# A change to a kernel

A Trainium2 kernel in raw Bass. Each change is traced through the code before it is run; then its result is given, and at the end why.

## The inputs

From the reference program:

~~~python
kernel_name = 'mk_hybrid_d2_jaxref_r8_120c12'
~~~

The reference program's inputs, by name, type and shape:

~~~text
L0_attn_a_x: float32 [16, 256, 128]
L0_attn_a_conv1_w: float32 [512, 1, 5]
L0_attn_a_conv1_b: float32 [512]
L0_attn_a_conv2_w: float32 [128, 4, 5]
L0_attn_a_conv2_b: float32 [128]
L0_attn_a_ln0_g: float32 [128]
L0_attn_a_ln0_b: float32 [128]
L0_attn_a_Wq: float32 [4, 128, 128]
L0_attn_a_bq: float32 [4, 128]
L0_attn_a_Wk: float32 [4, 128, 128]
L0_attn_a_bk: float32 [4, 128]
L0_attn_a_Wv: float32 [4, 128, 128]
L0_attn_a_bv: float32 [4, 128]
L0_attn_a_lnA_g: float32 [4, 128]
L0_attn_a_lnA_b: float32 [4, 128]
L0_attn_a_W1: float32 [128, 512]
L0_attn_a_b1: float32 [512]
L0_attn_a_W2: float32 [512, 128]
L0_attn_a_b2: float32 [128]
L0_attn_a_ln2_g: float32 [128]
L0_attn_a_ln2_b: float32 [128]
L0_attn_b_w_qkv: float32 [384, 128]
L0_attn_b_w_proj: float32 [128, 128]
L0_ffn_router_w: float32 [8, 128]
L0_ffn_router_b: float32 [8]
L0_ffn_expert_w: float32 [8, 128, 128]
L0_ffn_expert_b: float32 [8, 128]
L1_attn_a_Wqkv: float32 [128, 384]
L1_attn_a_bqkv: float32 [384]
L1_attn_a_Wo: float32 [128, 128]
L1_attn_a_bo: float32 [128]
L1_attn_b_Wqkv: float32 [384, 128]
L1_attn_b_bqkv: float32 [384]
L1_attn_b_Wo: float32 [128, 128]
L1_attn_b_bo: float32 [128]
L1_attn_b_wq: float32 [8]
L1_attn_b_wk: float32 [8]
L1_ffn_gamma: float32 [128]
L1_ffn_beta: float32 [128]
L1_ffn_Wr: float32 [128, 8]
L1_ffn_br: float32 [8]
L1_ffn_W1: float32 [8, 128, 512]
L1_ffn_b1: float32 [8, 512]
L1_ffn_W2: float32 [8, 512, 128]
L1_ffn_b2: float32 [8, 128]
~~~

## The kernel

This version passes the check below. Parts that the changes do not touch are left out, as marked.

~~~python
from collections import namedtuple
from contextlib import ExitStack
import numpy as np
import concourse.bass as bass
from concourse import mybir
F32 = mybir.dt.float32
BF16 = mybir.dt.bfloat16
U32 = mybir.dt.uint32
I32 = mybir.dt.int32
ALU = mybir.AluOpType
ACT = mybir.ActivationFunctionType
AX = mybir.AxisListType
P = 128
# ... lines 14 to 16 left out
C = 128
NH = 16
HD = C // NH
# ... lines 20 to 25 left out
FJ = FF // P
E = 8
# ... lines 28 to 32 left out
HALF = B * NT // PARTS
SLOTS = 2 * P
# ... lines 35 to 38 left out
GR = 4
GROUPS = HALF // GR
def semaphores(nc, ctx, prefix, names):
    sems = {n: nc.alloc_semaphore(f"{prefix}_{n}") for n in names.split()}
    def clear():
        nc.clear_and_free_semaphores(list(sems.values()))
        nc.all_engine_barrier()
    ctx.callback(clear)
    return sems
def finished(eng, sem, n):
    if isinstance(n, int) and n < 0:
        return
    eng.wait_ge(sem, n + 1)
# ... lines 52 to 56 left out
def turn(nc, out, in_, ident):
    return nc.tensor.matmul(out, lhsT=in_, rhs=ident, start=True, stop=True, is_transpose=True)
def spread(ap, n):
    return ap.unsqueeze(len(ap.shape)).broadcast_to([*ap.shape, n])
# ... lines 61 to 63 left out
    U = 2
    steps = B // U
    M2 = N // 2
# ... lines 67 to 74 left out
    RING = 3
# ... lines 76 to 78 left out
        def sb(name, shape, dt=F32):
            return ctx.enter_context(nc.sbuf_tensor("cv_" + name, shape, dt))
# ... lines 81 to 83 left out
        w1 = sb("w1", [P, NG, P])
        v2 = sb("v2", [P, NG * 3 * NT])
        m2 = sb("m2", [P, GC])
        w2 = sb("w2", [P, NG, 3, RW])
# ... lines 88 to 103 left out
        HT, ident, PS = g["HT"], g["ident"], g["PS"]
        shelf = [nc.dram_tensor(f"turned{k}", (C, NT * SPAN), F32, kind="Internal").ap() for k in range(2)]
        kept = [t.rearrange("(g c) (t x) -> c g t x", c=GC, t=NT) for t in shelf]
        block = ctx.enter_context(nc.Block())
# ... lines 108 to 120 left out
        def _(sp):
            xd = g["x_dram"].rearrange("b (m p) c -> m b p c", p=NT)
            sp.dma_start(xp[:, 0:2 * U], xd[:, 0:2 * U]).then_inc(s["x_first"], 16)
            for dst, src in g["first_loads"]:
                sp.dma_start(dst, src).then_inc(s["w"], 16)
            for dst, src in weights:
                sp.dma_start(dst, src).then_inc(s["w"], 16)
            for q in range(1, 4):
                sp.dma_start(xp[:, 4 * q:4 * q + 4], xd[:, 4 * q:4 * q + 4]).then_inc(s["x_rest"], 16)
            for i in range(steps):
                sp.wait_ge(s["rT"], i + 1)
                if i >= 2:
                    sp.wait_ge(s[f"im{(i - 2) % RING}"], 16 * SH * ((i - 2) // RING + 1))
                sp.dma_start(shelf[i % 2], rT[:, i % 2].rearrange("c t x -> c (t x)")).then_inc(s["kept"], 16)
                sp.wait_ge(s["kept"], 16 * (i + 1))
                if i >= RING:
                    sp.wait_ge(s["cy"], SETS * (i - RING + 1))
                for k in range(SH):
                    at, par = divmod(k, NT)
                    sp.dma_start(im[GC * k:GC * (k + 1), i % RING, :, 0:SPAN - 2],
                                 kept[i % 2][:, :, par, at:at + SPAN - 2]).then_inc(s[f"im{i % RING}"], 16)
                if i == 1:
                    for dst, src in g["loads"]:
                        sp.dma_start(dst, src).then_inc(s["later"], 16)
            sp.wait_ge(s["later"], 16 * len(g["loads"]))
# ... lines 146 to 357 left out
def linear_phase(nc, g):
    U = 4
    K = B * L
    with ExitStack() as ctx:
        s = semaphores(nc, ctx, "la", "zero pkv pq kv q k qs ks kcs ksum kmean km kvm kvbd kv2 kv2s den dens z qc qsn out yz y "
                                      "stats mv ve nm rstd shift un unt h blank late rows")
        def sb(name, shape, dt=F32):
            return ctx.enter_context(nc.sbuf_tensor("la_" + name, shape, dt))
# ... lines 366 to 391 left out
        HT, ident, PS = g["HT"], g["ident"], g["PS"]
        A = [PS[:, 2 * u, :] for u in range(U)]
        D = [PS[:, 2 * u + 1, :] for u in range(U)]
        block = ctx.enter_context(nc.Block())
# ... lines 396 to 404 left out
        def _(sp):
            xd = g["x_dram"].rearrange("b (h p) c -> p b h c", p=P)
            sp.dma_start(g["X"][:, :, :, :], xd).then_inc(s["late"], 16)
            for dst, src in g["late_loads"]:
                sp.dma_start(dst, src).then_inc(s["late"], 16)
            sp.wait_ge(s["blank"], 1)
            for u in range(PARTS):
                rows = g["xs"][u].rearrange("(k p f) c -> k p (f c)", p=P, f=SLOTS // P)
                for k in range(TILES):
                    sp.dma_start(rows[k], blank[:, :]).then_inc(s["rows"], 16)
            sp.wait_ge(s["late"], 16 * (len(g["late_loads"]) + 1))
            sp.wait_ge(s["rows"], 16 * PARTS * TILES)
# ... lines 417 to 641 left out
def ffn_phase(nc, g):
    U = 2
    steps = B // U
    with ExitStack() as ctx:
        s = semaphores(nc, ctx, "ff", "zero fixed tick atick h0 up gl down y yt stats mv vareps rstd un ug ub x")
        def sb(name, shape, dt=F32):
            return ctx.enter_context(nc.sbuf_tensor("ff_" + name, shape, dt))
# ... lines 649 to 658 left out
        X, HT, ident, PS = g["X"], g["HT"], g["ident"], g["PS"]
# ... lines 660 to 666 left out
        block = ctx.enter_context(nc.Block())
# ... lines 668 to 676 left out
        def _(pool):
            pool.memset(half[:, :, :], -0.5).then_inc(s["zero"], 1)
            pool.memset(eps[:, :, :], LN_EPS_A).then_inc(s["zero"], 1)
            pool.wait_ge(s["zero"], 2)
            pool.memset(g["parts"][:, :, :, :, :, :], 0.0).then_inc(s["fixed"], 1)
            pool.memset(g["va"][:, :, :, :, HD:], 1.0).then_inc(s["fixed"], 1)
            pool.wait_ge(s["fixed"], 2)
            pool.memset(g["parts"][:, :, :, 1, :, 3 * HD:3 * HD + 2], 1.0).then_inc(s["fixed"], 1)
            def step(i, par, next1, next2):
                pool.wait_ge(s["mv"], i + 1)
                pool.tensor_tensor(ve[:, :, :], mv[:, :, :, 1], eps[:, :, :], ALU.add).then_inc(s["vareps"], 1)
                pool.wait_ge(s["vareps"], i + 1)
                pool.tensor_tensor(rstd[:, :, :], ve[:, :, :], half[:, :, :], ALU.pow).then_inc(s["rstd"], 1)
                all_un = un[:, :, :, :].rearrange("p u h c -> p (u h) c")
                pool.wait_ge(s["un"], i + 1)
                pool.tensor_tensor(all_un, all_un, gain, ALU.mult).then_inc(s["ug"], 1)
            rounds(pool, step)
# ... lines 694 to 723 left out
        def _(pe):
            def first(i, par, u):
                pe.wait_ge(s["h0"], i * U + u + 1)
                finished(pe, s["gl"], (i - 1) * U + u)
                for j in range(FJ):
                    last = pe.matmul(up[u][:, j, :], lhsT=g["W1"][:, j * P:(j + 1) * P], rhs=h[:, par, u, :],
                                     start=True, stop=True)
                last.then_inc(s["up"], 1)
            def second(i, par, u):
                pe.wait_ge(s["gl"], i * U + u + 1)
                for j in range(FJ):
                    last = pe.matmul(D[u][:, 0:N], lhsT=g["W2"][:, j, :], rhs=gl[:, par, u, j, :],
                                     start=(j == 0), stop=(j == FJ - 1))
                last.then_inc(s["down"], 1)
            def step(i, par, next1, next2):
                for u in range(U):
                    if next1:
                        first(i + 1, 1 - par, u)
                    second(i, par, u)
                finished(pe, s["un"], i - 1)
                for u in range(U):
                    pe.wait_ge(s["y"], i * U + u + 1)
                    for t in range(NT):
                        last = turn(nc, T[u][:, t * P:(t + 1) * P], y[:, u, t * P:(t + 1) * P], ident[:, :])
                    last.then_inc(s["yt"], 1)
            for u in range(U):
                first(0, 0, u)
            rounds(pe, step)
        @block.scalar
        def _(act):
            act.preload_act_table_set("gelu_and_others")
            act.activation(g["identb"][:, :], ident[:, :], ACT.Copy)
            act.activation(g["trib"][:, :], g["tri"][:, 0, 0:P], ACT.Copy)
            def load(i, par):
                held(act, s["y"], (i - 1) * U - 1, s["atick"])
                for u in range(U):
                    act.activation(h[:, par, u, :], hv[:, i, u, :], ACT.Copy).then_inc(s["h0"], 1)
            def hidden(i, par):
                for u in range(U):
                    act.wait_ge(s["up"], i * U + u + 1)
                    for j in range(FJ):
                        last = act.activation(gl[:, par, u, j, :], up[u][:, j, :], ACT.Gelu, bias=g["b1"][:, j:j + 1])
                    last.then_inc(s["gl"], 1)
            def step(i, par, next1, next2):
                if next1:
                    hidden(i + 1, 1 - par)
                if next2:
                    load(i + 2, par)
            load(0, 0)
            load(1, 1)
            hidden(0, 0)
            rounds(act, step)
def moe0_phase(nc, g, name):
    U = 2
    steps = B // U
    EB = E // 2
# ... lines 780 to 782 left out
    with ExitStack() as ctx:
        s = semaphores(nc, ctx, name, "zero tick stats mv vareps rstd nm shift r rt rT lg lgb mx d eq rank best hot sum ex w ws wst "
                                      "wsT bias bx acc all side ptick part added")
        def sb(nm, shape, dt=F32):
            return ctx.enter_context(nc.sbuf_tensor(name + nm, shape, dt))
# ... lines 788 to 805 left out
        X, ident, PS = g["X"], g["ident"], g["PS"]
# ... lines 807 to 811 left out
        block = ctx.enter_context(nc.Block())
# ... lines 813 to 896 left out
                v.tensor_tensor(ht, ht, first, ALU.mult).then_inc(s["rank"], 1)
                beside(10)
                v.wait_ge(s["rank"], i + 1)
                v.tensor_reduce(mt, ht, AX.X, ALU.max).then_inc(s["best"], 1)
# ... lines 901 to 910 left out
                v.tensor_tensor(ht, ht, spread(wt, E), ALU.mult).then_inc(s["ws"], 1)
# ... lines 912 to 1007 left out
        def _(act):
            def prepare_r(i):
                finished(act, s["rt"], i - 1)
                act.wait_ge(s["shift"], i + 1)
                for u in range(U):
                    for h in range(NT):
                        last = act.activation(r[:, u, h, :], xv[:, i, u, h, :], ACT.Identity, bias=shift[:, u, h:h + 1],
                                              scale=rstd[:, u, h:h + 1])
# ... lines 1016 to 1036 left out
            def weigh(i, par, h):
                for u in range(U):
                    act.wait_ge(s["all"], ((i * NT + h) * 2 + 1) * U + u + 1)
                    for e in range(EB):
                        act.activation(side[:, par, e, u, h, :], Y[u][:, 1, e * C:(e + 1) * C], ACT.Copy,
                                       scale=hot[:, par, u, h, EB + e:EB + e + 1]).then_inc(s["side"], 1)
            def step(i, par, ahead):
                act.wait_ge(s["ws"], i + 1)
# ... lines 1045 to 1050 left out
                if ahead:
                    prepare_wsT(i + 1)
# ... lines 1053 to 1062 stand in the diff
    KEYED = 3 * HD
    ROWS = KEYED + (2 if keep_max else 0)
    HN = NH // 2
    PAIRS = NH // 2
    normed = norm_eps is not None
    if keep_max:
        AHEAD0, AHEAD1, AHEAD2 = 4, 3, 2
        NSB, EXPS = 3, 1
# ... lines 1071 to 1082 left out
    else:
        AHEAD0, AHEAD1, AHEAD2 = 3, 2, 1
        NSB, EXPS = 4, 2
# ... lines 1086 to 1098 left out
    with ExitStack() as ctx:
# ... lines 1100 to 1106 stand in the diff
        eps = sb("eps", [P, NT])
# ... lines 1108 to 1133 left out
        X, ident, PS = g["X"], g["ident"], g["PS"]
        parts, va, identb, trib = g["parts"], g["va"], g["identb"], g["trib"]
        wqkv, wo = g[name + "_wqkv"], g[name + "_wo"]
        SB = [PS[:, i, :] for i in range(NSB)]
        if keep_max:
            MB = PS[:, 3:5, :]
            OB, M0, M1 = PS[:, 5, :], PS[:, 6, :], PS[:, 7, :]
            bank_qkv, bank_k, bank_q = (M1, M0), M1, M0
# ... lines 1142 to 1147 stand in the diff
        def lane(h):
            return RW * (h % S)
# ... lines 1150 to 1159 stand in the diff
                pool.tensor_tensor(ve[:, :], mv[:, :, 1], eps[:, :], ALU.add).then_inc(s["vareps"], 1)
# ... lines 1161 to 1302 left out
        def _(v):
# ... lines 1304 to 1462 left out
            def route_step(b, h):
# ... lines 1464 to 1473 left out
                if b == LAST_UNIT + 1:
                    if h == 13:
                        route.count(v, 0)
                    if h == 15:
# ... lines 1478 to 1488 stand in the diff
                    take_q(0)
# ... lines 1490 to 1496 left out
                if b == 1 and not keep_max:
# ... lines 1498 to 1503 stand in the diff
                    if j == 0:
# ... lines 1505 to 1521 left out
        def _(pe):
# ... lines 1523 to 1566 left out
            def scores(b, j):
# ... lines 1568 to 1573 left out
                for t in range(NT):
                    lo = t * P if causal else 0
                    at = N if t else 0
                    for h in (2 * j, 2 * j + 1):
# ... lines 1578 to 1581 left out
                        if t == NT - 1:
# ... lines 1583 to 1588 stand in the diff
                    pe.wait_ge(s["oT0"], b + 1)
# ... lines 1590 to 1686 left out
            def step_plain(b):
                for h in range(NH):
# ... lines 1689 to 1722 left out
                    if h == AT["proj"] and b:
# ... lines 1724 to 1729 stand in the diff
                prepare_qkv(0, 1)
# ... lines 1731 to 1752 left out
            else:
# ... lines 1754 to 1763 stand in the diff
                prepare_qkv(1, 1)
# ... lines 1765 to 1772 left out
        def _(act):
# ... lines 1774 to 1792 left out
            def exps(b, h):
                act.wait_ge(s["sc"], b * NH + h + EXPS)
                finished(act, s["pv"], (b * NH + h - RING) // S * S + S - 1)
                if EXPS == 1:
                    act.activation(prob[:, h % RING, 0:n_prob], SB[(b * NH + h) % NSB][:, 0:n_prob], ACT.Exp,
                                   scale=scale).then_inc(s["exp"], 1)
# ... lines 1799 to 1860 left out
                prepare_rT(1)
# ... lines 1862 to 1870 stand in the diff
        return ctx.enter_context(nc.sbuf_tensor(name + nm, shape, dt))
    half = sb("half", [P, GR])
    plus = sb("plus", [P, GR])
    minus = sb("minus", [P, GR])
    eps = sb("eps", [P, GR])
# ... lines 1876 to 1888 left out
    nT = sb("nT", [P, 2, GR * P])
    lg = sb("lg", [P, HALF, E])
# ... lines 1891 to 1897 stand in the diff
    ca = sb("ca", [P, 8 + HALF, E], BF16)
    cb = sb("cb", [P, 8 + HALF, E], BF16)
    gt = sb("gt", [P, E, MOST])
# ... lines 1901 to 1906 left out
    pf = sb("pf", [P, 2, HALF])
# ... lines 1908 to 1920 stand in the diff
    def clear(pool):
# ... lines 1922 to 1926 left out
        for t in (ab, ca, cb):
# ... lines 1928 to 1936 stand in the diff
    def stats(v, i):
        for t in range(i * GR, (i + 1) * GR):
            last = v.bn_stats(st[:, t // HALF, t % HALF, :], xg[:, t, :])
        last.then_inc(s["stats"], 1)
    def aggr(v, i):
        v.wait_ge(s["stats"], i + 1)
# ... lines 1943 to 1945 left out
    def root(pool, i, step):
# ... lines 1947 to 1970 left out
    def scaled(act, i, side):
        u, _ = part(i)
# ... lines 1973 to 1980 left out
        u, _ = part(i)
# ... lines 1982 to 2011 left out
    def choose(v, u, part):
# ... lines 2013 to 2027 left out
        if part == 2:
            v.wait_ge(s["q2"], u + 1)
            finished(v, s["p1"], u - 1)
            v.tensor_tensor(h1[:, :, :], pr[:, :, :], spread(s1[:, u, :], E), ALU.is_equal).then_inc(s["eq"], 1)
            v.wait_ge(s["eq"], u + 1)
            v.tensor_tensor(h1[:, :, :], h1[:, :, :], first, ALU.mult).then_inc(s["rank1"], 1)
            v.wait_ge(s["rank1"], u + 1)
            v.tensor_reduce(mx[:, :], h1[:, :, :], AX.X, ALU.max).then_inc(s["best"], 1)
            v.wait_ge(s["best"], u + 1)
# ... lines 2037 to 2049 stand in the diff
            v.tensor_reduce(mx[:, :], h2[:, :, :], AX.X, ALU.max).then_inc(s["best2"], 1)
            v.wait_ge(s["best2"], u + 1)
            v.tensor_tensor(h2[:, :, :], h2[:, :, :], spread(mx[:, :], E), ALU.is_equal).then_inc(s["hot2"], 1)
            v.wait_ge(s["hot2"], u + 1)
            finished(v, s["rank"], u - 1)
# ... lines 2055 to 2061 stand in the diff
        v.wait_ge(s["zero"], 9)
        v.tensor_tensor(ca[:, 8:, :], ab[:, 8:, :], ab[:, 7:7 + HALF, :], ALU.add).then_inc(s["c1"], 1)
        v.wait_ge(s["c1"], u + 1)
        v.tensor_tensor(cb[:, 8:, :], ca[:, 8:, :], ca[:, 6:6 + HALF, :], ALU.add).then_inc(s["c2"], 1)
        v.wait_ge(s["c2"], u + 1)
# ... lines 2067 to 2073 stand in the diff
        pe.wait_ge(s["c8"], u + 1)
        finished(pe, s["rb"], u - 1)
        pe.matmul(M[:, 0:HALF * E], lhsT=trinb[:, :], rhs=ab[:, 8:, :].rearrange("p t e -> p (t e)"),
                  start=True, stop=False)
        pe.matmul(M[:, 0:HALF * E], lhsT=onesb[:, :], rhs=cb[:, 8:, :].rearrange("p t e -> p (t e)"),
                  start=False, stop=True)
        pe.matmul(M[:, HALF * E:HALF * E + E], lhsT=onesb[:, :], rhs=cb[:, 7 + HALF, :],
                  start=True, stop=True).then_inc(s["rank"], 1)
    def place(v, u, part, M):
        rank = M[:, 0:HALF * E].rearrange("p (t e) -> p t e", e=E)
        total = M[:, HALF * E:HALF * E + E]
        many = g["many"][:, :].unsqueeze(1).broadcast_to([P, E, MOST])
# ... lines 2086 to 2088 left out
            v.tensor_tensor(gt[:, :, :], spread(total, MOST), many, ALU.is_gt).then_inc(s["gt"], 1)
            v.wait_ge(s["gt"], u + 1)
            finished(v, s["base"], u - 1)
            v.tensor_reduce(na[:, 8:], gt[:, :, :], AX.X, ALU.add).then_inc(s["many"], 1)
            v.wait_ge(s["many"], u + 1)
            v.tensor_tensor(nb[:, 8:], na[:, 8:], na[:, 7:7 + E], ALU.add).then_inc(s["e1"], 1)
# ... lines 2095 to 2106 left out
        if part == 1:
# ... lines 2108 to 2113 left out
            v.tensor_scalar(te[:, u, :], tef[:, :], float(E - 1), None, ALU.min).then_inc(s["te"], 1)
            v.wait_ge(s["f2"], u + 1)
            v.tensor_reduce(pf[:, 1, :], t2[:, :, :], AX.X, ALU.add).then_inc(s["p2"], 1)
            v.wait_ge(s["f1"], u + 1)
            v.tensor_reduce(pf[:, 0, :], h1[:, :, :], AX.X, ALU.add).then_inc(s["p1"], 1)
            v.wait_ge(s["p2"], u + 1)
            v.wait_ge(s["p1"], u + 1)
            v.tensor_copy(pos[:, u], pf[:, :, :]).then_inc(s["pos"], 1)
    def scatter(pool, u, t, k):
        if t == 0 and k == 0:
            pool.wait_ge(s["pos"], u + 1)
# ... lines 2125 to 2171 stand in the diff
                u, i = divmod(q, TILES)
                if i == 0:
                    sp.wait_ge(o["te"], u + 1)
# ... lines 2175 to 2180 stand in the diff
                finished(sp, s["xt"], q - RING)
                sp.dma_start(xin[:, q % RING], xt_rows[u][:, i]).then_inc(s[f"x{q % RING}"], 16)
            def store(q):
                sp.wait_ge(s["y"], q + 1)
                sp.dma_start(yt_rows[q // TILES][:, q % TILES], yo[:, q % RING]).then_inc(s[f"y{q % RING}"], 16)
# ... lines 2186 to 2200 left out
        def _(pool):
            def gather(u):
                for k in range(RING):
                    pool.wait_ge(s[f"y{k}"], 16 * (((u + 1) * TILES - 1 - k) // RING + 1))
                for t in range(HALF):
                    finished(pool, s["cm"], u * HALF + t - GY)
                    for k in range(2):
                        pool.indirect_dma_start(gy[:, (u * HALF + t) % GY, k, :], None, ys[u],
                                                bass.IndirectOffsetOnAxis(ap=pos[:, u, k, t:t + 1], axis=0))\
                            .then_inc(s[f"g{(u * HALF + t) % GY}"], 16)
            for i in range(GROUPS, 2 * GROUPS):
                for step in range(3):
                    route.root(pool, i, step)
            for at in range(2 * HALF):
                pool.wait_ge(s["down"], 8 + at // 3)
                route.scatter(pool, 1, at // 2, at % 2)
            gather(0)
            if out is not None:
# ... lines 2219 to 2233 stand in the diff
                for j in range(HJ, FJ):
# ... lines 2235 to 2243 stand in the diff
                v.wait_ge(s["cm1"], u * HALF + t + 1)
                v.scalar_tensor_tensor(out=x, in0=gy[:, (u * HALF + t) % GY, 1, :], scalar=s2[:, u, t:t + 1], in1=x,
                                       op0=ALU.mult, op1=ALU.add).then_inc(s["cm"], 1)
            def aside(q):
                if 1 <= q <= GROUPS:
# ... lines 2249 to 2260 left out
                    route.count(v, 1)
# ... lines 2262 to 2289 stand in the diff
            if out is not None:
                for t in range(HALF):
# ... lines 2292 to 2314 stand in the diff
                for h in range(T2):
                    last = turn(nc, XT[:, h * P:(h + 1) * P], xin[:, q % RING, h, :], ident[:, :])
# ... lines 2317 to 2323 stand in the diff
                        at = (k * HJ + j) * P
                        last = pe.matmul(UP[q % 2][k][:, j * SLOTS:(j + 1) * SLOTS], lhsT=wr[:, q % RING, at:at + P],
# ... lines 2326 to 2363 stand in the diff
            for q in range(Q):
# ... lines 2365 to 2368 left out
                down(q)
                aside(q)
# ... lines 2371 to 2380 stand in the diff
                act.activation(xT[:, q % 2, :], XT[:, 0:SLOTS], ACT.Identity, bias=g["beta"][:, 0:1],
                               scale=g["gamma"][:, 0:1]).then_inc(s["xT"], 1)
            def relu(q):
                act.wait_ge(s["up0"], q + 1)
                finished(act, s["down"], q - 2)
                for j in range(HJ):
# ... lines 2387 to 2398 stand in the diff
                        route.scaled(act, GROUPS + 2 + q, side)
                if q < GROUPS:
# ... lines 2401 to 2409 stand in the diff
                    route.scaled(act, i, side)
            relu(0)
            take_in(1)
            for q in range(Q):
                if q + 1 < Q:
# ... lines 2415 to 2421 stand in the diff
        def sb(name, shape, dt=F32):
            return ctx.enter_context(nc.sbuf_tensor(name, shape, dt))
        g = {"x_dram": d["x"]}
        g["X"] = sb("X", [P, B, NT, C])
        g["HT"] = sb("HT", [P, B, N])
        g["PS"] = ctx.enter_context(nc.psum_tensor("PS", [P, 8, 512], F32))
# ... lines 2428 to 2430 left out
        g["trib"] = sb("trib", [P, P], BF16)
# ... lines 2432 to 2438 stand in the diff
        def const(name, shape, when="loads"):
            g[name] = sb("k_" + name, shape)
            full = g[name][tuple(slice(None) for _ in shape)]
            g[when].append((full, d[name]))
        const("ident", [P, P], "first_loads")
# ... lines 2444 to 2447 left out
        conv_phase(nc, g)
# ... lines 2449 to 2464 stand in the diff
            sparse_phase(nc, g, "m1b", route, out)
# ... lines 2466 to 2479 left out
def tables():
# ... lines 2481 to 2499 left out
    t["many"] = np.tile(np.arange(MOST, dtype=np.float32) * SLOTS, (P, 1))
# ... lines 2501 to 2505 left out
    w1 = w1.reshape(ng, gc, MULT, TAPS)
# ... lines 2507 to 2511 left out
    w2 = w2.reshape(ng, gc, MULT, TAPS)
# ... lines 2513 to 2578 left out
~~~

## The check

Each version is built for the chip and then run in the instruction-level simulator with its race detector on. The run must end, and the outputs must be finite and agree with the reference within bounds. A version can fail by a data race, a semaphore race, a deadlock, NaN or inf, wrong values, a read of memory that it has not written, or a refusal by the build. The simulator fills memory that was never written with NaN and refuses most reads of bytes that still belong to an earlier tile.

## Change 1, to the kernel above

~~~diff
--- before.py
+++ after.py
@@ -1053,10 +1053,10 @@
                 if i + 2 < steps:
                     prepare_r(i + 2)
             rounds(prepare, step)
-Routing = namedtuple("Routing", "s rb1 ones8 ws s1 s2 pos te clear consts stats aggr root residual scaled turn_rows take_rows "
+Routing = namedtuple("Routing", "s s1 s2 pos te clear consts stats aggr root residual scaled turn_rows take_rows "
                                 "logits biased choose exps count ranks place scatter")
 def attention_phase(nc, g, name, scale=1.0, norm_eps=None, weights=False, bias=False, causal=False, keep_max=False,
-                    deflate=False, route=None, tail=False):
+                    deflate=False, route=None, tail=False, table=False):
     G = 4
     S = NH // G
     RING = 8
@@ -1100,7 +1100,8 @@
         s = semaphores(nc, ctx, name, "zero consts stats mv vareps rstd r rt rT qkv0 qkv1 raw0 raw sq ss sse ln root nwa "
                                       "nwb nwc rn unit wn hi lo kt qt kT qT top mx seg nhi0 nhi1 nlo0 nlo1 turn0 turn1 qh0 "
                                       "qh1 sc exp tri pv oT0 oT1 ot den y vsq vv vmax vinv yv dot dotv vd yd yt yT proj xb x"
-                                      + " tg0 tg1 tg2 tg3 tg4 tg5 tcm1 tcm" * tail)
+                                      + " tg0 tg1 tg2 tg3 tg4 tg5 tcm1 tcm" * tail
+                                      + " rb0 rb1 cps cs tps vconst vtab" * table)
         def sb(nm, shape, dt=F32):
             return ctx.enter_context(nc.sbuf_tensor(name + nm, shape, dt))
         half = sb("half", [P, NT])
@@ -1142,6 +1143,11 @@
         else:
             OB, M0, M1, M2 = PS[:, 4, :], PS[:, 5, :], PS[:, 6, :], PS[:, 7, :]
             bank_qkv, bank_k, bank_q = (M2, M2), M2, M1
+        if table:
+            rb1 = sb("rb1", [P, E, FJ, E])
+            ones8 = sb("ones8", [E, E])
+            cs = sb("cs", [E, C])
+            vconst = sb("vconst", [E, C])
         block = ctx.enter_context(nc.Block())
         def heads(ap):
             return ap.rearrange("p t (n d) -> p t n d", d=HD)
@@ -1150,10 +1156,19 @@
         def steps(step):
             for b in range(B):
                 step(b)
+        if table:
+            @block.sync
+            def _(sp):
+                sp.wait_ge(s["vconst"], 1)
+                sp.dma_start(g["vtab"], vconst[:, :].unsqueeze(1).broadcast_to([E, P, C])).then_inc(s["vtab"], 16)
+                sp.wait_ge(s["vtab"], 16)
         @block.gpsimd
         def _(pool):
             pool.memset(half[:, :], -0.5).then_inc(s["zero"], 1)
             pool.memset(eps[:, :], LN_EPS).then_inc(s["zero"], 1)
+            if table:
+                pool.memset(ones8[:, :], 1.0).then_inc(s["rb0"], 1)
+                pool.memset(rb1[:, :, :, :], 0.0).then_inc(s["rb0"], 1)
             pool.wait_ge(s["zero"], 2)
             def prepare_rstd(b):
                 pool.wait_ge(s["mv"], b + 1)
@@ -1478,11 +1493,26 @@
                         route.place(v, 0, 0, M1)
                 if b == LAST_UNIT + 2 and h == 8:
                     route.place(v, 0, 1, M1)
+            def bias_rows():
+                v.wait_ge(s["rb0"], 2)
+                for e in range(E):
+                    last = v.tensor_scalar(rb1[:, e, :, e], g["b1e"][:, e, :], 0.0, None, ALU.max)
+                last.then_inc(s["rb1"], 1)
+            def constant_rows():
+                v.wait_ge(s["cps"], 1)
+                v.tensor_tensor(cs[:, :], OB[0:E, 0:C], g["b2e"][:, :], ALU.add).then_inc(s["cs"], 1)
+                v.wait_ge(s["cs"], 1)
+                v.tensor_tensor(vconst[:, :], g["b2e"][:, :], cs[:, :], ALU.subtract).then_inc(s["cs"], 1)
+                v.wait_ge(s["cs"], 2)
+                v.wait_ge(s["tps"], 1)
+                v.tensor_tensor(vconst[:, :], vconst[:, :], OB[0:E, C:2 * C], ALU.add).then_inc(s["vconst"], 1)
             for b in range(2):
                 prepare_stats(b)
                 prepare_aggr(b)
                 if not keep_max:
                     prepare_r(b)
+            if table:
+                bias_rows()
             for b in range(2):
                 prepare_raw(b)
                 if keep_max and b == 1:
@@ -1498,6 +1528,8 @@
                     prepare_r(2)
                 if b == 0 and not keep_max:
                     take_q(0)
+                    if table:
+                        constant_rows()
             if keep_max:
                 for j in range(PAIRS):
                     prepare_max(0, j)
@@ -1583,6 +1615,8 @@
                             last.then_inc(s["sc"], 1)
             def products(b, gg):
                 if gg == 0:
+                    if table and b == 0:
+                        pe.wait_ge(s["vconst"], 1)
                     finished(pe, s["oT1"], b - 1)
                     pe.wait_ge(s["raw"], b + 1)
                 if gg == G // 2:
@@ -1724,6 +1758,18 @@
                         if b + AHEAD2 < B:
                             pe.wait_ge(s["qT"], b + AHEAD2 + 1)
                         complete_proj(b - 1)
+            def zero_rows(part):
+                if part == 0:
+                    pe.wait_ge(s["rb1"], 1)
+                    for e in range(E):
+                        for j in range(FJ):
+                            last = pe.matmul(OB[0:E, 0:C], lhsT=rb1[:, e, j, :], rhs=g["W2e"][:, e, j, :],
+                                             start=(e == 0 and j == 0), stop=(e == E - 1 and j == FJ - 1))
+                    last.then_inc(s["cps"], 1)
+                else:
+                    pe.wait_ge(s["cs"], 1)
+                    pe.matmul(OB[0:E, C:2 * C], lhsT=ones8[:, :], rhs=cs[:, :], start=True, stop=True)\
+                      .then_inc(s["tps"], 1)
             prepare_rt(0)
             if keep_max:
                 prepare_qkv(0, 0)
@@ -1754,10 +1800,14 @@
                 prepare_qkv(0, 0)
                 pe.wait_ge(s["raw0"], 1)
                 prepare_qkv(0, 1)
+                if table:
+                    zero_rows(0)
                 pe.wait_ge(s["raw"], 1)
                 turn_k(0)
                 turn_q(0)
                 prepare_rt(1)
+                if table:
+                    zero_rows(1)
                 pe.wait_ge(s["kT"], 1)
                 prepare_qkv(1, 0)
                 pe.wait_ge(s["raw0"], 2)
@@ -1862,9 +1912,9 @@
             steps(step)
             complete_oT(B - 1, 1)
             complete_yT(B - 1)
-def routing(nc, ctx, g, name, first_use=False):
+def routing(nc, ctx, g, name):
     s = semaphores(nc, ctx, name + "r", "zero stats mv vareps rstd v1 v2 v3 rstd2 v4 v5 v6 cols n xr nt nT lgm lgb mx d ex sum rsum p q2 eq "
-                                        "rank1 best hot1 rest mx2 eq2 rank2 best2 hot2 both ws c1 c2 c4 c8 rank gt many e1 "
+                                        "rank1 best hot1 rest mx2 eq2 rank2 best2 hot2 both c1 c2 c4 c8 rank gt many e1 "
                                         "e2 end base rb f1 p1 f2 p2 pos ge tef te sc0 sc1 consts")
     U = PARTS
     def sb(nm, shape, dt=F32):
@@ -1891,7 +1941,7 @@
     pr = sb("pr", [P, HALF, E])
     h1 = sb("h1", [P, HALF, E])
     h2 = sb("h2", [P, HALF, E])
-    ws = sb("ws", [P, U, HALF, E])
+    ws = sb("ws", [P, HALF, E])
     mx = sb("mx", [P, HALF])
     s1, s2, pos = g["s1"], g["s2"], g["pos"]
     ab = sb("ab", [P, 8 + HALF, E], BF16)
@@ -1908,13 +1958,11 @@
     ge = sb("ge", [P, TILES, E])
     tef = sb("tef", [P, TILES])
     te = sb("te", [P, U, TILES], I32)
-    rb1 = sb("rb1", [P, E, FJ, E]) if first_use else None
-    ones8 = sb("ones8", [E, E]) if first_use else None
     X, ident, xs = g["X"], g["ident"], g["xs"]
     xg = X[:, :, :, :].rearrange("p b h c -> p (b h) c")
     first = g["first"][:, :].unsqueeze(1).broadcast_to([P, HALF, E])
     bias = g["rb1"][:, :].unsqueeze(1).broadcast_to([P, GR, E])
-    ZEROED = 11 + 2 * first_use
+    ZEROED = 11
     def part(i):
         u, gi = divmod(i, GROUPS)
         return u, slice(gi * GR, (gi + 1) * GR)
@@ -1928,9 +1976,6 @@
             pool.memset(t[:, 0:8, :], 0.0).then_inc(s["zero"], 1)
         for t in (na, nb, nd):
             pool.memset(t[:, 0:8], 0.0).then_inc(s["zero"], 1)
-        if first_use:
-            pool.memset(ones8[:, :], 1.0).then_inc(s["zero"], 1)
-            pool.memset(rb1[:, :, :, :], 0.0).then_inc(s["zero"], 1)
         pool.wait_ge(s["zero"], ZEROED)
     def consts(act):
         act.activation(trinb[:, :], g["trin"][:, :], ACT.Copy).then_inc(s["consts"], 1)
@@ -2037,13 +2082,13 @@
             v.tensor_tensor(h1[:, :, :], h1[:, :, :], spread(mx[:, :], E), ALU.is_equal).then_inc(s["hot1"], 1)
         if part == 3:
             v.wait_ge(s["hot1"], u + 1)
-            v.scalar_tensor_tensor(out=ws[:, u], in0=h1[:, :, :], scalar=-2.0, in1=pr[:, :, :],
+            v.scalar_tensor_tensor(out=ws[:, :, :], in0=h1[:, :, :], scalar=-2.0, in1=pr[:, :, :],
                                    op0=ALU.mult, op1=ALU.add).then_inc(s["rest"], 1)
             v.wait_ge(s["rest"], u + 1)
-            v.tensor_reduce(s2[:, u, :], ws[:, u], AX.X, ALU.max).then_inc(s["mx2"], 1)
+            v.tensor_reduce(s2[:, u, :], ws[:, :, :], AX.X, ALU.max).then_inc(s["mx2"], 1)
             v.wait_ge(s["mx2"], u + 1)
             finished(v, s["f2"], u - 1)
-            v.tensor_tensor(h2[:, :, :], ws[:, u], spread(s2[:, u, :], E), ALU.is_equal).then_inc(s["eq2"], 1)
+            v.tensor_tensor(h2[:, :, :], ws[:, :, :], spread(s2[:, u, :], E), ALU.is_equal).then_inc(s["eq2"], 1)
             v.wait_ge(s["eq2"], u + 1)
             v.tensor_tensor(h2[:, :, :], h2[:, :, :], first, ALU.mult).then_inc(s["rank2"], 1)
             v.wait_ge(s["rank2"], u + 1)
@@ -2055,7 +2100,7 @@
             v.tensor_tensor(ab[:, 8:, :], h1[:, :, :], h2[:, :, :], ALU.add).then_inc(s["both"], 1)
     def exps(act, u):
         act.wait_ge(s["d"], u + 1)
-        finished(act, s["ws"], u - 1)
+        finished(act, s["rest"], u - 1)
         act.activation(pr[:, :, :], lg[:, :, :], ACT.Exp).then_inc(s["ex"], 1)
     def count(v, u):
         v.wait_ge(s["both"], u + 1)
@@ -2067,7 +2112,6 @@
         v.tensor_tensor(ca[:, 8:, :], cb[:, 8:, :], cb[:, 4:4 + HALF, :], ALU.add).then_inc(s["c4"], 1)
         v.wait_ge(s["c4"], u + 1)
         v.tensor_tensor(cb[:, 8:, :], ca[:, 8:, :], ca[:, 0:HALF, :], ALU.add).then_inc(s["c8"], 1)
-        v.tensor_tensor(ws[:, u], ab[:, 8:, :], pr[:, :, :], ALU.mult).then_inc(s["ws"], 1)
     def ranks(pe, u, M):
         pe.wait_ge(s["zero"], ZEROED)
         pe.wait_ge(s["consts"], 1)
@@ -2125,47 +2169,43 @@
             pool.wait_ge(s["n"], 2 * GROUPS * (u + 1))
         pool.indirect_dma_start(xs[u], bass.IndirectOffsetOnAxis(ap=pos[:, u, k, t:t + 1], axis=0),
                                 n[:, u, t, :], None).then_inc(s[f"sc{u}"], 16)
-    return Routing(s=s, rb1=rb1, ones8=ones8, ws=ws, s1=s1, s2=s2, pos=pos, te=te, clear=clear, consts=consts,
+    return Routing(s=s, s1=s1, s2=s2, pos=pos, te=te, clear=clear, consts=consts,
                    stats=stats, aggr=aggr, root=root, residual=residual, scaled=scaled, turn_rows=turn_rows,
                    take_rows=take_rows, logits=logits, biased=biased, choose=choose, exps=exps, count=count, ranks=ranks,
                    place=place, scatter=scatter)
-def sparse_phase(nc, g, name, route, out=None, first_use=False):
+def sparse_phase(nc, g, name, route, out=None):
     U = PARTS
     T2 = SLOTS // P
     Q = U * TILES
     RING = 4
     HJ = FJ // 2
-    INIT = (12, 17)
     COMBINE = TILES + 4
     with ExitStack() as ctx:
-        s = semaphores(nc, ctx, name, "rb1 cps cs tps vconst wst wT init xi w0 w1 w2 w3 x0 x1 x2 x3 xt xT up0 up1 ra rv "
+        s = semaphores(nc, ctx, name, "w0 w1 w2 w3 x0 x1 x2 x3 xt xT up0 up1 ra rv "
                                       "down y y0 y1 y2 y3 g0 g1 g2 g3 g4 g5 cm1 cm stored")
         o = route.s
         def sb(nm, shape, dt=F32):
             return ctx.enter_context(nc.sbuf_tensor(name + nm, shape, dt))
-        cs = sb("cs", [E, C]) if first_use else None
-        wT = sb("wT", [E, GR * P])
+        vr = sb("vr", [P, RING, C])
         wr = sb("wr", [P, RING, WROW])
         xin = sb("xin", [P, RING, T2, C])
         xT = sb("xT", [P, 2, SLOTS])
         hid = sb("hid", [P, 2, FJ, SLOTS])
         yo = sb("yo", [P, RING, T2, C])
         gy = g["gy"]
-        X, ident, PS, vconst = g["X"], g["ident"], g["PS"], g["vconst"]
-        rb1, ones8, ws, s1, s2, pos, te = (route.rb1, route.ones8, route.ws, route.s1, route.s2, route.pos, route.te)
+        X, ident, PS = g["X"], g["ident"], g["PS"]
+        s1, s2, pos, te = route.s1, route.s2, route.pos, route.te
         xg = X[:, :, :, :].rearrange("p b h c -> p (b h) c")
         xs, ys = g["xs"], g["ys"]
         xt_rows = [rows.rearrange("(i h p) c -> p i h c", h=T2, p=P) for rows in xs]
         yt_rows = [rows.rearrange("(i h p) c -> p i h c", h=T2, p=P) for rows in ys]
         XT = PS[:, 0, :]
         UP = [[PS[:, 1 + 2 * k + j, :] for j in range(2)] for k in range(2)]
-        DN = PS[:, 5, :]
+        DN = [PS[:, 5, k * SLOTS:(k + 1) * SLOTS] for k in range(2)]
         M, M2 = PS[:, 6, :], PS[:, 7, :]
         block = ctx.enter_context(nc.Block())
         def tile_of(u, t):
             return xg[:, u * HALF + t, :]
-        def group_of(u, gi):
-            return xg[:, u * HALF + gi * GR:u * HALF + (gi + 1) * GR, :]
         @block.sync
         def _(sp):
             def load(q):
@@ -2175,6 +2215,9 @@
                 e = sp.value_load(te[0:1, u, i:i + 1], min_val=0, max_val=E - 1)
                 finished(sp, s["down"], q - RING)
                 sp.dma_start(wr[:, q % RING, :], g["wtab"][bass.ds(e, 1), :, :].rearrange("o p w -> p (o w)"))\
+                  .then_inc(s[f"w{q % RING}"], 16)
+                finished(sp, s["y"], q - RING)
+                sp.dma_start(vr[:, q % RING, :], g["vtab"][bass.ds(e, 1), :, :].rearrange("o p c -> p (o c)"))\
                   .then_inc(s[f"w{q % RING}"], 16)
                 if i == 0:
                     sp.wait_ge(o[f"sc{u}"], 16 * 2 * HALF)
@@ -2219,15 +2262,6 @@
                 gather(1)
         @block.vector
         def _(v):
-            def bias_rows():
-                for e in range(E):
-                    last = v.tensor_scalar(rb1[:, e, :, e], g["b1e"][:, e, :], 0.0, None, ALU.max)
-                last.then_inc(s["rb1"], 1)
-            def add_init(u, gi):
-                v.wait_ge(o["xr"], GROUPS * u + gi + 1)
-                v.wait_ge(s["init"], GROUPS * u + gi + 1)
-                x = group_of(u, gi)
-                v.tensor_tensor(x, x, M2.rearrange("p (t c) -> p t c", c=C), ALU.add).then_inc(s["xi"], 1)
             def relu(q):
                 v.wait_ge(s["up1"], q + 1)
                 finished(v, s["down"], q - 2)
@@ -2235,9 +2269,16 @@
                     last = v.tensor_scalar(hid[:, q % 2, j, :], UP[q % 2][1][:, (j - HJ) * SLOTS:(j - HJ + 1) * SLOTS],
                                            wr[:, q % RING, FF + j:FF + j + 1], 0.0, ALU.add, ALU.max)
                 last.then_inc(s["rv"], 1)
+            def take_out(q):
+                v.wait_ge(s["down"], q + 1)
+                v.wait_ge(s[f"w{q % RING}"], 32 * (q // RING + 1))
+                if q >= RING:
+                    v.wait_ge(s[f"y{q % RING}"], 16 * (q // RING))
+                v.tensor_tensor(yo[:, q % RING], DN[q % 2].rearrange("p (h c) -> p h c", h=T2),
+                                vr[:, q % RING, :].unsqueeze(1).broadcast_to([P, T2, C]), ALU.add).then_inc(s["y"], 1)
             def combine(u, t):
                 x = tile_of(u, t)
-                v.wait_ge(s["xi"], GROUPS * (u + 1))
+                v.wait_ge(o["xr"], GROUPS * (u + 1))
                 v.wait_ge(s[f"g{(u * HALF + t) % GY}"], 32 * ((u * HALF + t) // GY + 1))
                 v.scalar_tensor_tensor(out=x, in0=gy[:, (u * HALF + t) % GY, 0, :], scalar=s1[:, u, t:t + 1], in1=x,
                                        op0=ALU.mult, op1=ALU.add).then_inc(s["cm1"], 1)
@@ -2262,28 +2303,16 @@
                 if q == 9:
                     route.place(v, 1, 0, M)
                     route.place(v, 1, 1, M)
-                for u in range(U):
-                    if INIT[u] + 2 <= q < INIT[u] + 2 + GROUPS:
-                        add_init(u, q - INIT[u] - 2)
                 if COMBINE <= q < COMBINE + HALF:
                     combine(0, q - COMBINE)
-            if first_use:
-                bias_rows()
             for i in range(GROUPS, 2 * GROUPS):
                 route.stats(v, i)
                 route.aggr(v, i)
-            if first_use:
-                v.wait_ge(s["cps"], 1)
-                v.tensor_tensor(cs[:, :], M[0:E, 0:C], g["b2e"][:, :], ALU.add).then_inc(s["cs"], 1)
-                v.wait_ge(s["cs"], 1)
-                v.tensor_tensor(vconst[:, :], g["b2e"][:, :], cs[:, :], ALU.subtract).then_inc(s["cs"], 1)
-                v.wait_ge(s["cs"], 2)
-                v.wait_ge(s["tps"], 1)
-                v.tensor_tensor(vconst[:, :], vconst[:, :], M[0:E, C:2 * C], ALU.add).then_inc(s["vconst"], 1)
             relu(0)
             for q in range(Q):
                 if q + 1 < Q:
                     relu(q + 1)
+                take_out(q)
                 aside(q)
             for t in range(Q - COMBINE, HALF):
                 combine(0, t)
@@ -2292,23 +2321,6 @@
                     combine(1, t)
         @block.tensor
         def _(pe):
-            def turn_weights(u, gi):
-                if gi == 0:
-                    pe.wait_ge(o["rb"], U)
-                    pe.wait_ge(o["ws"], u + 1)
-                finished(pe, s["wT"], GROUPS * u + gi - 1)
-                for t in range(GR):
-                    last = turn(nc, M[0:E, t * P:(t + 1) * P], ws[:, u, gi * GR + t, :], ident[:, :])
-                last.then_inc(s["wst"], 1)
-            def init(u, gi):
-                if u == 0 and gi == 0:
-                    pe.wait_ge(o["lgb"], 2 * GROUPS)
-                pe.wait_ge(s["wT"], GROUPS * u + gi + 1)
-                finished(pe, s["xi"], GROUPS * u + gi - 1)
-                for t in range(GR):
-                    last = pe.matmul(M2[:, t * C:(t + 1) * C], lhsT=wT[:, t * P:(t + 1) * P], rhs=vconst[:, :],
-                                     start=True, stop=True)
-                last.then_inc(s["init"], 1)
             def turn_in(q):
                 pe.wait_ge(s[f"x{q % RING}"], 16 * (q // RING + 1))
                 finished(pe, s["xT"], q - 1)
@@ -2317,7 +2329,7 @@
                 last.then_inc(s["xt"], 1)
             def up(q):
                 pe.wait_ge(s["xT"], q + 1)
-                pe.wait_ge(s[f"w{q % RING}"], 16 * (q // RING + 1))
+                pe.wait_ge(s[f"w{q % RING}"], 32 * (q // RING + 1))
                 for k in range(2):
                     finished(pe, s[("ra", "rv")[k]], q - 2)
                     for j in range(HJ):
@@ -2326,38 +2338,22 @@
                                          rhs=xT[:, q % 2, :], start=True, stop=True)
                     last.then_inc(s[("up0", "up1")[k]], 1)
             def down(q):
-                finished(pe, s["y"], q - 1)
+                finished(pe, s["y"], q - 2)
                 pe.wait_ge(s["ra"], q + 1)
                 pe.wait_ge(s["rv"], q + 1)
                 for h in range(T2):
                     for j in range(FJ):
                         at = FF + FJ + j * C
-                        last = pe.matmul(DN[:, h * C:(h + 1) * C], lhsT=hid[:, q % 2, j, h * P:(h + 1) * P],
+                        last = pe.matmul(DN[q % 2][:, h * C:(h + 1) * C], lhsT=hid[:, q % 2, j, h * P:(h + 1) * P],
                                          rhs=wr[:, q % RING, at:at + C], start=(j == 0), stop=(j == FJ - 1))
                 last.then_inc(s["down"], 1)
             def aside(q):
                 if 1 <= q <= GROUPS:
                     route.logits(pe, GROUPS + q - 1, M2)
                 if q < GROUPS:
-                    if q == 0 and first_use:
-                        pe.wait_ge(s["vconst"], 1)
                     route.turn_rows(pe, GROUPS + q, M)
                 if q == 8:
                     route.ranks(pe, 1, M)
-                for u in range(U):
-                    if INIT[u] <= q < INIT[u] + GROUPS:
-                        turn_weights(u, q - INIT[u])
-                    if INIT[u] + 1 <= q < INIT[u] + 1 + GROUPS:
-                        init(u, q - INIT[u] - 1)
-            if first_use:
-                pe.wait_ge(s["rb1"], 1)
-                for e in range(E):
-                    for j in range(FJ):
-                        last = pe.matmul(M[0:E, 0:C], lhsT=rb1[:, e, j, :], rhs=g["W2e"][:, e, j, :],
-                                         start=(e == 0 and j == 0), stop=(e == E - 1 and j == FJ - 1))
-                last.then_inc(s["cps"], 1)
-                pe.wait_ge(s["cs"], 1)
-                pe.matmul(M[0:E, C:2 * C], lhsT=ones8[:, :], rhs=cs[:, :], start=True, stop=True).then_inc(s["tps"], 1)
             turn_in(0)
             up(0)
             turn_in(1)
@@ -2371,10 +2367,6 @@
         @block.scalar
         def _(act):
             act.preload_act_table_set("exp_and_others")
-            def take_weights(u, gi):
-                act.wait_ge(s["wst"], GROUPS * u + gi + 1)
-                finished(act, s["init"], GROUPS * u + gi - 1)
-                act.activation(wT[:, :], M[0:E, :], ACT.Copy).then_inc(s["wT"], 1)
             def take_in(q):
                 act.wait_ge(s["xt"], q + 1)
                 finished(act, s["up1"], q - 2)
@@ -2387,12 +2379,6 @@
                     last = act.activation(hid[:, q % 2, j, :], UP[q % 2][0][:, j * SLOTS:(j + 1) * SLOTS], ACT.Relu,
                                           bias=wr[:, q % RING, FF + j:FF + j + 1])
                 last.then_inc(s["ra"], 1)
-            def take_out(q):
-                act.wait_ge(s["down"], q + 1)
-                if q >= RING:
-                    act.wait_ge(s[f"y{q % RING}"], 16 * (q // RING))
-                act.activation(yo[:, q % RING].rearrange("p h c -> p (h c)"), DN[:, 0:T2 * C], ACT.Copy)\
-                   .then_inc(s["y"], 1)
             def aside(q):
                 if q < 2:
                     for side in range(2):
@@ -2401,9 +2387,6 @@
                     route.take_rows(act, GROUPS + q, M)
                 if q == 5:
                     route.exps(act, 1)
-                for u in range(U):
-                    if INIT[u] <= q < INIT[u] + GROUPS:
-                        take_weights(u, q - INIT[u])
             take_in(0)
             for i in range(GROUPS, GROUPS + 2):
                 for side in range(2):
@@ -2415,7 +2398,6 @@
                     relu(q + 1)
                 if q + 2 < Q:
                     take_in(q + 2)
-                take_out(q)
                 aside(q)
 def build(nc, d, out):
     with ExitStack() as ctx:
@@ -2432,7 +2414,7 @@
         g["first_loads"], g["loads"], g["late_loads"] = [], [], []
         for n in CONV:
             g[n] = d[n]
-        g["vconst"] = sb("vconst", [E, C])
+        g["vtab"] = nc.dram_tensor("no_input_rows", (E, P, C), F32, kind="Internal").ap()
         g["wtab"] = d["wtab"]
         g["xs"] = [nc.dram_tensor(f"rows_in{u}", (ROWS, C), F32, kind="Internal").ap() for u in range(PARTS)]
         g["ys"] = [nc.dram_tensor(f"rows_out{u}", (ROWS, C), F32, kind="Internal").ap() for u in range(PARTS)]
@@ -2449,16 +2431,16 @@
         linear_phase(nc, g)
         ffn_phase(nc, g)
         moe0_phase(nc, g, "m0a")
-        attention_phase(nc, g, "a0", norm_eps=1.1920928955078125e-07, scale=HD ** -0.5, deflate=True)
+        attention_phase(nc, g, "a0", norm_eps=1.1920928955078125e-07, scale=HD ** -0.5, deflate=True, table=True)
         moe0_phase(nc, g, "m0b")
         g["s1"] = sb("s1", [P, PARTS, HALF])
         g["s2"] = sb("s2", [P, PARTS, HALF])
         g["pos"] = sb("pos", [P, PARTS, 2, HALF], U32)
         g["gy"] = sb("gy", [P, GY, 2, C])
         with ExitStack() as kept:
-            route = routing(nc, kept, g, "m1a", first_use=True)
+            route = routing(nc, kept, g, "m1a")
             attention_phase(nc, g, "a1", scale=HD ** -0.5, bias=True, causal=True, keep_max=True, route=route)
-            sparse_phase(nc, g, "m1a", route, first_use=True)
+            sparse_phase(nc, g, "m1a", route)
         with ExitStack() as kept:
             route = routing(nc, kept, g, "m1b")
             attention_phase(nc, g, "a2", norm_eps=1e-6, weights=True, bias=True, keep_max=True, route=route, tail=True)
~~~

### Trace

1. The diff in order.
 - `Routing` loses `rb1 ones8 ws`; `attention_phase` gains `table` and seven semaphores: rb0, rb1, cps, cs, tps, vconst, vtab.
 - New a0 buffers `rb1`, `ones8`, `cs`, `vconst`. A new sync block stores `vconst` to DRAM `vtab`. Pool adds two memsets.
 - Vector adds `bias_rows` and `constant_rows`; PE adds `zero_rows(0/1)` into `OB` (bank 4) and a wait in `products`.
 - `routing`: `ws` loses its U dimension and its late product; ZEROED becomes 11; `exps` waits `rest`.
 - `sparse_phase`: the weight-turning and `init` chain goes; `vr` arrives; each `w` semaphore gets two DMAs; `DN` becomes two halves of bank 5; `take_out` moves from ACT to Vector; `down` waits `y` for q-2; `combine` waits `xr`.
 - `build`: `vtab` replaces the global `vconst`; `table=True` on a0.

2. Does the a0 constant chain have its inputs? Both pool memsets increment rb0, and `v.wait_ge(s["rb0"], 2)` needs both. Eight strided `tensor_scalar` writes fill the rest, with the last incrementing rb1; the Trainium skill calls the Vector queue strict FIFO. PE waits rb1 before reading. `ones8` is read only after `cs`, which follows Vector's rb0 wait. `b1e`, `b2e`, `W2e` come through the load lists; the printed ones are waited in conv and linear, both before a0. Their own `const` lines are left out.

3. Can a0 deadlock? PE runs `zero_rows(0)`, wait raw 1, `turn_k(0)`, `turn_q(0)`, `prepare_rt(1)`, `zero_rows(1)`. Vector runs `bias_rows` before `prepare_raw(0)`, so rb1 needs nothing that PE issues after `prepare_rt(0)`. `constant_rows` follows `take_q(0)`, and cps was signalled before `turn_q(0)`. It raises cs to 1, PE answers with tps, and Vector ends with vconst. `prepare_rt(1)` stands between; its body is left out, but the `prepare_r` loop over b=0,1 ran earlier. No printed cycle appears.

4. Is bank 4 shared badly in a0? The 8·FJ accumulating matmuls finish at cps before Vector reads columns 0:C. The tps matmul waits cs, which follows that read. Vector then waits tps. `products` at b=0, gg=0 waits vconst before it touches `OB`. `SB` occupies banks 0 to 3 and M0 to M2 banks 5 to 7. Each access to bank 4 here is ordered.

5. Is `vtab` complete before it is read? The source [E,P,C] keeps partitions in dim 0, repeats with step zero, and writes every one of E·P·C destination elements once. SP waits vtab 16 before its block ends, so the source is not released early. The sparse loads come in later phases. That closes.

6. Routing: is single `ws` safe across u=0 and u=1? `rest`, `mx2` and `eq2` all run on Vector with waits between; u=1 writes in a later call after u=0's reads. `exps` overwrites `pr` for u=1 after `finished(act, s["rest"], 0)`. Earlier readers of `pr`, including the visible `is_equal`, lie before `rest` in Vector order with `eq`, `best`, `hot1` waited. ZEROED = 11 matches 13 minus the two removed memsets. The printed lines close it.

7. Weights and `vr`. For q=0, w0 receives 16 from `wr` and 16 from `vr`; `up(0)` waits 32, needing both. `load(4)` issues `wr` after down(0) and `vr` after y(0). Could its first 16 stand in for a missing part of trip 0? No: down(0) follows the wait for 32. At q=4 the threshold is 64. `vr` slot 0 is read by `take_out(0)` and rewritten only after `finished(sp, s["y"], 0)`. No mixed count remains.

8. `take_out` on Vector: `yo[:, q % RING]` is [P,T2,C]; `DN[q % 2]` rearranged has T2·C = 256 elements, and the `vr` broadcast matches. One PSUM input and one SBUF input are legal. Reuse of `yo` waits `y{q%RING}` at 16·(q//RING): q=4 waits 16 on y0, the first store. `combine` needs `xr` for residual completion; the `xi` wait belonged to the removed addition.

9. Now `down`. `DN = [PS[:, 5, k * SLOTS:(k + 1) * SLOTS] for k in range(2)]` gives columns 0:256 and 256:512, each 1 KiB, both in the one 2 KiB bank 5 on all 128 partitions. Earlier `finished(pe, s["y"], q - 1)` kept PE off the bank until the reader had finished. Now it is `q - 2`. Question: can down(q+1) write while take_out(q) reads?

10. Trips: down(0) and down(1) have no y wait (n = -2, -1). Vector issues relu(0), relu(1), take_out(0). down(1) waits ra 2 and rv 2. rv 2 is produced by relu(1), which Vector issues before take_out(0), so rv does not order take_out(0) ahead of down(1). Middle trip q=8: down(9) waits y ≥ 8, which is take_out(7); rv ≥ 10 comes from relu(9), again before take_out(8). Last pair: down(Q-1) waits y ≥ Q-2, so take_out(Q-3); take_out(Q-2) is still free.

11. Could another PE wait supply the order? `up(q)` waits xT, w and the ra/rv of q-2. `turn_in` waits x and xT. For trips above 8 the printed PE `aside` does nothing at all after the removal. `load(q+4)` waits y(q), which bears on later trips only: up(9) needs load(9), hence y(5). The loop lines between `for q in range(Q):` and `down(q)` are left out; the printed bodies carry no wait on y(q) for down(q+1).

12. Different columns do not help. The Trainium skill's PSUM page says a TensorE write and a VectorE read in the same bank and quadrant collide even at disjoint columns, and that the hardware does not arbitrate. The `UP` double buffers use separate banks 1 to 4, so they do not meet this. `start=True` clearing bits of the other half is harmless by itself, as that half's sums are finished.

13. Forecast: values would follow if the bank could serve both engines, and the a0 chain and shared `w` counts hold. The fault met first should be the unordered pair on bank 5, PE's down(q+1) against Vector's take_out(q). The remaining doubt is whether the detector reports a same-bank pair at different columns, or requires actual overlap in time, since up(q+2) lies between the two downs.

Verdict before the run: it fails with a data race (chance of passing: 30 in 100).

### Result

The version failed with a data race.

~~~text
PsumBankConflict: PSUM bank conflict (core 0): DVE READ(PS) and the earlier PE WRITE(PS) both use PSUM bank 5, partitions 0-31, and nothing orders them: the earlier instruction is PE instruction #6440 and engine DVE is only synchronized with PE instructions through #6426.
Prior Instruction I-22808 :  PE Matmult out=[dt.float32@PS_set+2816:[[4096, 128], [1, 128]]] in=[dt.float32@m1awr_set+1928:[[4112, 128], [1, 128]], dt.float32@m1ahid_set+1792:[[2048, 128], [1, 128]]] start_tensor_calc=False stop_tensor_calc=True tile_size=(128, 128) tile_position=(0, 0) 
Current Instruction I-22178 : DVE TensorTensor wait:S[m1a_w0]>=32 out=[dt.float32@m1ayo_set:[[1024, 128], [1, 256]]] in=[dt.float32@PS_set+2560:[[4096, 128], [1, 256]], dt.float32@m1avr_set:[[512, 128], [0, 2], [1, 128]]] op=AluOpType.add  update:S[m1a_y]++1
~~~

## Trying a fix

Steps 9 and 10 found this. DVE's `take_out(0)` reads `PS_set+2560`, half 0 of bank 5; PE #6440 writes `+2816`, half 1, in `down(1)` (`h=0`, `j=3`). `down` must wait for the preceding `y`; no whole bank stands free throughout.

~~~diff
--- before.py
+++ after.py
@@ -2339,5 +2339,5 @@
                     last.then_inc(s[("up0", "up1")[k]], 1)
             def down(q):
-                finished(pe, s["y"], q - 2)
+                finished(pe, s["y"], q - 1)
                 pe.wait_ge(s["ra"], q + 1)
                 pe.wait_ge(s["rv"], q + 1)
~~~

Each `down(q)` now follows `take_out(q - 1)`, so PE and DVE alternate on bank 5; the table, `vr` and both halves stay. The new wait should close no cycle: `take_out(q - 1)` directly follows `relu(q)`, whose `rv` `down(q)` already awaits, and needs only earlier `down`, loads and stores. No space total changes. A later fault hidden by this one, likely in left-out routing order, is the remaining risk, judged small. Chance of passing: 88 in 100.

The patched version passed the check.

The pass bears out the cure: the one restored wait orders `take_out(q - 1)` before `down(q)` in every trip, and undoes nothing else. It gives up the overlap of `down(q)` with the preceding read, so the two halves of `DN` are kept though one would now do. The pass does not prove the other hunks one by one, and the patched version was not run on a chip. That the new wait closes no cycle rested partly on SP's left-out loop, which places the stores that `take_out` awaits; the passing run ended, so it met no deadlock there.

## Why change 1 failed

The rule is in the message and on the PSUM page of the Trainium skill: two engines on one bank and quadrant must be ordered, whatever the columns. Before the change, `finished(pe, s["y"], q - 1)` held each `down` until the reader, then on ACT, had finished with the bank.

A run on a chip could fail too: where the accesses overlap, that page gives `PSUM_COLLISION` and mostly wrong read data.

The trace in hindsight. The forecast was right. Steps 9, 10 and 12 decided it and hold: one bank for both halves, no y wait in `down(1)`, `rv` produced ahead of the read, and the bank rule for disjoint columns.

Step 13's "up(q+2) lies between the two downs" rests on left-out loop lines, and step 6 on left-out lines of `choose`; steps 2, 3 and 11 say themselves that lines are left out.

The failing run settles step 13's doubt: the checker reports a same-bank pair at different columns, and the ground it gives is the missing order, not an overlap in time. The patched version keeps the a0 chain, the doubled `w` counts and the single `ws`, and its pass shows no checker fault there.

To carry over. When a PSUM buffer is split in two and the producer's wait is relaxed by one trip, check that the halves lie in different banks or in different quadrants; two halves that share a bank and a quadrant still need the matmul ordered after the other engine's read.
